# A change to a kernel

A Trainium2 kernel in raw Bass. Each change is traced through the code before it is run; then its result is given, and at the end why.

## The inputs

From the reference program:

~~~python
kernel_name = 'mk_flamingo_gated_d2_seqx_r4_040c79'
~~~

The reference program's inputs, by name, type and shape:

~~~text
x: float32 [2, 1024, 256]
ctx_768: float32 [2, 154, 192]
g_xattn: float32 [2]
g_ffn: float32 [2]
L0_xattn_Wq: float32 [256, 1024]
L0_xattn_Wk: float32 [192, 1024]
L0_xattn_Wv: float32 [192, 1024]
L0_xattn_Wo: float32 [1024, 256]
L0_xattn_bo: float32 [256]
L0_ffn_W1: float32 [8, 256, 1024]
L0_ffn_b1: float32 [8, 1024]
L0_ffn_W2: float32 [8, 512, 256]
L0_ffn_b2: float32 [8, 256]
L0_ffn_Wr: float32 [256, 8]
L0_ffn_br: float32 [8]
L1_xattn_Wq: float32 [256, 1024]
L1_xattn_Wk: float32 [192, 1024]
L1_xattn_Wv: float32 [192, 1024]
L1_xattn_Wout: float32 [1024, 256]
L1_xattn_bout: float32 [256]
L1_ffn_cn_w1: float32 [256, 256]
L1_ffn_cn_b1: float32 [256]
L1_ffn_cn_w2: float32 [256, 128]
L1_ffn_cn_b2: float32 [128]
L1_ffn_cn_w3: float32 [128, 64]
L1_ffn_cn_b3: float32 [64]
L1_ffn_cn_w4: float32 [64, 1]
L1_ffn_cn_b4: float32 [1]
L1_ffn_gc_w1: float32 [256, 128]
L1_ffn_gc_b1: float32 [128]
L1_ffn_gc_w2: float32 [128, 64]
L1_ffn_gc_b2: float32 [64]
L1_ffn_gc_w3: float32 [64, 1]
L1_ffn_gc_b3: float32 [1]
L1_ffn_adaptive_range: float32 [1]
~~~

## The kernel

This version passes the check below. Parts that the changes do not touch are left out, as marked.

~~~python
from contextlib import ExitStack
import numpy as np
import concourse.bass as bass
from concourse import mybir
F32 = mybir.dt.float32
F32R = mybir.dt.float32r
U32 = mybir.dt.uint32
ALU = mybir.AluOpType
ACT = mybir.ActivationFunctionType
AX = mybir.AxisListType
P = 128
EPS = 1e-5
class Attention:
    def __init__(self, index, heads_per_step, keys, remainder_width, scale, bodies):
        self.index = index
# ... lines 16 to 22 left out
        self.scale = scale
# ... lines 24 to 26 left out
def flamingo(nc, t_in, out):
    B, S, D = t_in["x"].shape
    T = B * S
    NT = T // P
    DK = D // P
# ... lines 32 to 34 left out
    INNER = t_in["L0_xattn_Wq"].shape[1]
    NC = INNER // P
# ... lines 37 to 45 left out
    STEPS = 4 * NT
    TOP = 2
    SLOTS = (TOP * T + E * (P - 1)) // P
    assert SLOTS % 2 == 1
    with ExitStack() as ctx:
        def sb(name, shape, dt=F32):
            return ctx.enter_context(nc.sbuf_tensor(name, shape, dt))
        sems = {}
        def sem(name):
            if name not in sems:
                sems[name] = ctx.enter_context(nc.semaphore(name))
            return sems[name]
        banks = ctx.enter_context(nc.psum_tensor("banks", [P, 8, 512], F32))
        x = sb("x", [P, NT, D])
        ident = sb("ident", [P, P])
# ... lines 61 to 65 left out
        zero_eps = sb("zero_eps", [P, 2])
        minus_half = sb("minus_half", [P, NT])
        rstd = sb("rstd", [P, NT])
        xn = sb("xn", [P, D])
        x_biased = sb("x_biased", [P, 2, D])
        xT = sb("xT", [P, 2, DK, P])
        gated_bo = sb("gated_bo", [P, D])
        ctxT = sb("ctxT", [CK, 2, KEYS])
        ctx_rem1 = sb("ctx_rem1", [CK, 2, P])
        BLK = 4 * P
        NB = T // BLK
        CYCLES = 3
        ones = sb("ones", [P, P])
        before = sb("before", [P, P])
        def split_parts(offset, **shapes):
            with ExitStack() as place:
                if offset:
                    place.enter_context(nc.sbuf_tensor("before_" + "_".join(shapes), [P, offset], F32))
                return [place.enter_context(nc.sbuf_tensor(n, shape, F32R)) for n, shape in shapes.items()]
        KW = KEYS + 2
        oT_high, oT_low = split_parts(NT * D, oT_high=[P, 2, NC, P], oT_low=[P, 2, NC, P])
        K_low, Wo_low = split_parts(E * DK * H2 - NC * (KW + D), K_low=[P, NC, KW], Wo_low=[P, NC, D])
        w1_region = sb("W1", [P, E * DK * H2])
        W1 = w1_region[:].rearrange("p (e k n) -> p e k n", e=E, k=DK)
        class Region:
            def __init__(self, name, size):
                self.buffer, self.at = sb(name, [P, size]), 0
            def part(self, n, pattern="p n -> p n", rows=P, dt=F32, **dims):
                view = self.buffer[0:rows, self.at:self.at + n]
                self.at += n
                if dt != F32:
                    view = view.bitcast(dt)
                return view.rearrange(pattern, **dims) if dims else view
        A_SIZE = 2 * NC * 308 + 2 * NC * 3 * P + 6 * 640 + 4 * NC * P
        Wo_high, = split_parts(NC * KW, Wo_high=[P, NC, D])
        K_high, = split_parts(2 * NC * 308 + NC * 3 * P, K_high=[P, NC, KW])
        oT0_high, = split_parts(A_SIZE - 2 * NC * P, oT0_high=[P, 2, NC, P])
        q_high, q_low = split_parts(A_SIZE - 4 * NC * P, q_high=[P, 2, NC, P], q_low=[P, 2, NC, P])
        reg_a = Region("region_a", A_SIZE)
        K0 = reg_a.part(2 * NC * 308, "p (b c n) -> p b c n", b=2, c=NC)
        V = reg_a.part(2 * NC * 3 * P, "p (b c i n) -> p b c i n", b=2, c=NC, i=3)
        probs = reg_a.part(2 * 640, "p (r n) -> p r n", r=2)
        normed = reg_a.part(2 * 640, "p (r n) -> p r n", r=2)
        probsT = reg_a.part(2 * 640, "p (r n) -> p r n", r=2)
        q = reg_a.part(2 * NC * P, "p (r c n) -> p r c n", r=2, c=NC)
        oT = reg_a.part(2 * NC * P, "p (r c n) -> p r c n", r=2, c=NC)
        ctx_rem = oT.rearrange("p r c n -> p (r c n)")[0:CK, 0:4 * P].rearrange("p (k b n) -> p k b n", k=2, b=2)
        ctx_rows = probsT.rearrange("p r n -> p (r n)")[:, 0:3 * DC].rearrange("p (r d) -> p r d", r=3)
        K1 = K0.rearrange("p b c n -> p (b c n)")[:, 0:NC * KW].rearrange("p (c n) -> p c n", c=NC)
        reg_a.at = 0
        b1 = reg_a.part(E * H2, "p (e n) -> p e n", e=E)
        W2 = reg_a.part(E * HK * D, "p (e k n) -> p e k n", e=E, k=HK)
        b2 = reg_a.part(E * D, "p (e n) -> p e n", e=E)
        reg_a.at = 0
        h1T = reg_a.part(NB * 2 * BLK, "p (j m n) -> p j m n", j=NB, m=2)
        h2T = reg_a.part(NB * BLK, "p (j n) -> p j n", j=NB)
        h3T = reg_a.part(NB * BLK, "p (j n) -> p j n", j=NB)
        twist = reg_a.part(4 * D * NB, "p (t d) -> p t d", d=D)
        Wo0_high, Wo0_low = split_parts(0, Wo0_high=[P, NC, D], Wo0_low=[P, NC, D])
        oT0_low, = split_parts(6 * INNER, oT0_low=[P, 2, NC, P])
        oT_parts = ((oT0_high, oT0_low), (oT_high, oT_low))
        Wo_parts = ((Wo0_high, Wo0_low), (Wo_high, Wo_low))
        reg_b = Region("region_b", 8704)
        Wk = reg_b.part(2 * INNER, "p (k n) -> p k n", rows=CK, k=2)
        Wv = reg_b.part(2 * INNER, "p (k n) -> p k n", rows=CK, k=2)
        Wq = reg_b.part(DK * INNER, "p (k n) -> p k n", k=DK)
        Wo = reg_b.part(NC * D, "p (c n) -> p c n", c=NC)
        reg_b.at = 0
        xn_all = reg_b.part(NT * D, "p (t d) -> p t d", t=NT)
        xg = reg_b.part(2 * D, "p (r d) -> p r d", r=2)
        xgT = reg_b.part(2 * D, "p (r k n) -> p r k n", r=2, k=DK)
        y_slot = reg_b.part(2 * D, "p (r d) -> p r d", r=2)
        a_act = reg_b.part(2 * H, "p (r n) -> p r n", r=2)
        g_act = reg_b.part(2 * H, "p (r n) -> p r n", r=2)
        xeT = reg_b.buffer[:, reg_b.at - 4 * H:reg_b.at - 4 * H + 4 * D].rearrange("p (r k n) -> p r k n", r=4, k=DK)
        actT = reg_b.part(2 * H, "p (r k n) -> p r k n", r=2, k=HK)
        F16 = mybir.dt.float16
        reg_b.at = NT * D
        in_row = reg_b.part(TOP * NT * P // 2, "p (q m) -> p q m", dt=F16, q=TOP * NT)
        numbered = reg_b.part(TOP * NT * SLOTS // 2, "p (q j) -> p q j", dt=F16, q=TOP * NT)
        in_tile = reg_b.part(TOP * NT * SLOTS, "p (q j) -> p q j", q=TOP * NT)
        reg_b.at = 6 * INNER + NC * D
        iota_s = reg_b.part(SLOTS)
        slot_start = reg_b.part(SLOTS)
        iota_row = reg_b.part(P)
        token_id = reg_b.part(NT)
        at = [0]
        def late(n, pattern="p n -> p n", rows=P, **dims):
            view = w1_region[0:rows, at[0]:at[0] + n]
            at[0] += n
            return view.rearrange(pattern, **dims) if dims else view
        cur = late(NT * D, "p (t d) -> p t d", t=NT)
        assert at[0] == NT * D
        curT = late(NB * DK * BLK, "p (j k n) -> p j k n", j=NB, k=DK)
        cw1 = late(DK * 256, "p (k n) -> p k n", k=DK)
        cw2 = late(2 * 128, "p (k n) -> p k n", k=2)
        cw3, cw4 = late(64), late(1, rows=64)
        cb1, cb2, cb3, cb4 = late(2), late(1), late(1, rows=64), late(1)
        gw1 = late(DK * 128, "p (k n) -> p k n", k=DK)
        gw2, gw3 = late(64), late(1, rows=64)
        gb1, gb2, gb3 = late(1), late(1, rows=64), late(1)
        reach = late(1)
        gw3_wide = late(P, rows=64)
        mean_sb = late(4, "p (k b) -> p k b", k=DK)
        g1, g2, g3 = late(2), late(2, rows=64), late(2)
        half_b4, half_gb3 = late(1), late(1)
        slope = late(2)
        level = late(4, "p (q b) -> p q b", q=2)
        level_part = late(2)
        gelu_table = late(1)
        block_sum = late(DK * NB, "p (k j) -> p k j", k=DK)
        mean_sum = late(4, "p (k b) -> p k b", k=DK)
        tf = late(NT)
        y_pair = late(4 * D, "p (r i d) -> p r i d", r=2, i=2)
        coef = late(NT * 4, "p (t q) -> p t q", t=NT)
        assert at[0] <= E * DK * H2 - NC * (KW + D)
        Wr = sb("Wr", [P, DK, E])
# ... lines 183 to 210 left out
        xn_rows = nc.dram_tensor("xn_rows", [T, D], F32, kind="Internal").ap()
        y_slots = nc.dram_tensor("y_slots", [SLOTS * P, D], F32, kind="Internal").ap()
# ... lines 213 to 219 left out
        kmean = sb("kmean", [P, NC])
        scores = banks[:, 0:4, :].rearrange("p (r u) n -> p r u n", r=2)
        probsT_ps = banks[:, 4:6, :].rearrange("p u n -> p (u n)")
        o_ps = banks[:, 6, :]
        misc_ps = banks[:, 7, :]
# ... lines 225 to 228 left out
        def load_keys_values(eng, layer):
            for w, dst, name in (("Wk", Wk, "wk_in"), ("Wv", Wv, "wv_in")):
                src = t_in[f"L{layer}_xattn_{w}"].rearrange("(k p) n -> p k n", p=CK)
                eng.dma_start(dst, src).then_inc(sem(name), 16)
# ... lines 233 to 238 left out
        def kv_units(L):
            units = [("k", c, 0) for c in range(NC)]
# ... lines 241 to 248 left out
        def kv_bank(n):
            return banks[:, n % 4] if n < NC else banks[:, 4 + (n - NC) % 3]
        def pe_kv(pe, L, kinds):
            base = KV0 * L.index
            pe.wait_ge(sem("wk_in"), 16 * (L.index + 1))
            for n, (kind, a, half) in enumerate(kv_units(L)):
                if kind not in kinds:
                    continue
                if n == NC:
                    pe.wait_ge(sem("wv_in"), 16 * (L.index + 1))
                    pe.wait_ge(sem("rem_ready"), 2)
                if n >= (4 if n < NC else NC + 3):
                    pe.wait_ge(sem("kv_sb"), base + n - (3 if n < NC else 2))
                bank = kv_bank(n)
                for k in range(2):
                    if kind == "k":
                        o, l, r = bank[:, 0:KEYS], Wk[:, k, a * P:(a + 1) * P], ctxT[:, k, :]
                    else:
                        r = Wv[:, k, half * 512:(half + 1) * 512]
                        start = a * (NKEY if L.index == 0 else P)
                        l = ctxT[:, k, start:start + P] if kind == "v" else (
# ... lines 270 to 273 left out
        def dve_kv(dve, L, kinds, halves=range(NC)):
            base = KV0 * L.index
            for n, (kind, a, half) in enumerate(kv_units(L)):
                if kind not in kinds or a not in halves:
# ... lines 278 to 280 left out
                if kind == "k" and L.index == 0:
                    for i in range(2):
                        rows = slice(64 * i, 64 * i + 64)
                        last = dve.tensor_scalar_mul(K0[rows, :, a, i * NKEY:(i + 1) * NKEY],
                                                     bank[rows, 0:KEYS].rearrange("p (b n) -> p b n", b=2), L.scale)
                elif kind == "k":
                    last = dve.tensor_scalar(K1[:, a, 0:KEYS], bank[:, 0:KEYS], L.scale, 0.0, ALU.mult, ALU.add,
                                             accum_out=kmean[:, a:a + 1])
                elif kind == "v" and L.index == 0:
# ... lines 290 to 293 left out
                elif kind == "v":
# ... lines 295 to 306 left out
        def bodies(eng, L, emit):
            for first, end, peeled, before, batch, after in L.bodies:
                if peeled:
                    emit(first, first == 0, end == NT // 2, before, batch, after)
                else:
                    with eng.Fori(first, end) as i:
# ... lines 313 to 326 left out
        def pe_transpose_x(pe, src):
            for k in range(DK):
                mm = pe.transpose(misc_ps[:, k * P:(k + 1) * P], src[:, k * P:(k + 1) * P], ident[:])
            mm.then_inc(sem("xt_ps"), 1)
        def pe_q(pe, r, half):
            for c in range(4):
                for k in range(DK):
                    mm = pe.matmul(misc_ps[:, c * P:(c + 1) * P], Wq[:, k, (4 * half + c) * P:(4 * half + c + 1) * P],
                                   xT[:, r, k, :], start=(k == 0), stop=(k == DK - 1))
            mm.then_inc(sem("q_ps"), 1)
        def pe_probsT(pe, L, g):
            for m in range(5):
                mm = pe.transpose(probsT_ps[:, m * P:(m + 1) * P], normed[:, g % 2, m * P:(m + 1) * P], ident[:])
# ... lines 340 to 347 left out
        def pe_out(pe, L, r):
            for c in range(NC):
                mm = pe_split(pe, misc_ps[:, 0:D], [part[:, r, c, :] for part in oT_parts[L.index]],
                              [part[:, c, :] for part in Wo_parts[L.index]], c == 0, c == NC - 1)
            mm.then_inc(sem("y_ps"), 1)
        def pe_attention(pe, L):
            t0, s0 = NT * L.index, STEPS * L.index
# ... lines 355 to 362 left out
            pe.wait_ge(sem("kv_sb"), KV0 * L.index + NC)
# ... lines 364 to 368 left out
            def emit(i, first, last, before, batch, after):
                for r in range(2):
                    t = 2 * i + r
                    t_first, t_last = first and r == 0, last and r == 1
                    for g in range(4):
                        s = 4 * t + g
                        if not (t_last and g == 3):
# ... lines 376 to 378 left out
                            elif gn == 2:
# ... lines 380 to 390 left out
                        if g == 0 and not t_last:
                            pe.wait_ge(sem("q_sb"), 2 * (t0 + t) + 2)
                            if not first:
# ... lines 394 to 402 left out
                        if g == 3 and not t_first:
# ... lines 404 to 407 left out
                            pe.wait_ge(sem("o_sb"), s0 + 4 * t)
                            if first:
                                pe.wait_ge(sem("Wo_split"), 2 + L.index)
                            pe_out(pe, L, 1 - r)
                        if not (t_first and g < 2):
                            pe.wait_ge(sem("pt_sb_act"), s0 + s - 1)
                            pe.wait_ge(sem("pt_sb_dve"), s0 + s - 1)
                            if not (t_first and g == 2):
                                pe.wait_ge(sem("o_sb"), s0 + s - 2)
                            pe_pv(pe, (g - 2) % 4, before if (g < 2 and r == 0) else batch)
            bodies(pe, L, emit)
            pe.wait_ge(sem("p_norm"), s0 + STEPS)
            pe.wait_ge(sem("pt_sb_act"), s0 + STEPS - 1)
# ... lines 421 to 426 stand in the diff
                pe_pv(pe, s % 4, L.bodies[-1][4])
            pe.wait_ge(sem("o_sb"), s0 + STEPS)
            pe.wait_ge(sem("y_done"), t0 + NT - 1)
            pe_out(pe, L, 1)
        def stats_of(dve, t, which, slot=None):
            into = stats[:, t, :] if slot is None else loop_stats[:, slot, :]
            dve.bn_stats(into, tile_of(x, t)).then_inc(sem(f"stats_{which}"), 1)
        def aggregate(dve, t, which, count, signal=True, slot=None):
            if count is not None:
                dve.wait_ge(sem(f"stats_{which}"), count)
            into = mean_var[:, t] if slot is None else moments[:, slot]
            a = dve.bn_aggr(into, stats[:, t, :] if slot is None else loop_stats[:, slot, :])
            if signal:
                a.then_inc(sem(f"var_{which}"), 1)
        def pool_rstd(pool, t, n, which, count, slot=None):
            at = slice(t, t + n) if isinstance(t, int) else bass.ds(t, n)
            source = mean_var[:, at] if slot is None else moments[:, slot:slot + 1]
            pool.wait_ge(sem(f"var_{which}"), count)
            pool.tensor_tensor(mean_var[:, at], source, zero_eps[:, :].unsqueeze(1).broadcast_to([P, n, 2]), ALU.add)\
                .then_inc(sem(f"shift_{which}"), 1)
            pool.wait_ge(sem(f"shift_{which}"), count)
            pool.tensor_tensor(rstd[:, at], mean_var[:, at, 1], minus_half[:, 0:n], ALU.pow)\
# ... lines 449 to 467 left out
        def dve_attention(dve, L):
            t0, s0 = NT * L.index, STEPS * L.index
# ... lines 470 to 493 left out
            if L.index == 1:
                dve.wait_ge(sem("kv_sb"), KV0 + NC)
# ... lines 496 to 538 left out
            def evacuate_o(s, g, r):
                high, low = oT_parts[L.index]
                dve.wait_ge(sem("o_high"), s0 + s + 1)
                part = slice(2 * g, 2 * g + 2)
                dve.tensor_tensor(low[:, r, part, :], o_ps[:, 0:2 * P].rearrange("p (u n) -> p u n", u=2),
                                  high[:, r, part, :].bitcast(F32), ALU.subtract).then_inc(sem("o_sb"), 1)
            def add_y(t, r):
                dve.wait_ge(sem("y_ps"), t0 + t + 1)
                dve.wait_ge(sem("xb_ready"), t0 + t + 1)
                dve.scalar_tensor_tensor(tile_of(x, t), misc_ps[:, 0:D], gates[:, L.index:L.index + 1],
                                         x_biased[:, r, :], ALU.mult, ALU.add).then_inc(sem("y_done"), 1)
            def emit(i, first, last, before, batch, after):
                for r in range(2):
                    t = 2 * i + r
                    t_first, t_last = first and r == 0, last and r == 1
                    for g in range(4):
                        s = 4 * t + g
                        mixing = L.index == 1 and (not isinstance(t, int) or t + 4 < NT)
                        if g == 0 and not first:
                            dve.wait_ge(sem("y_done"), t0 + t - 1)
                        if g == 2 and not first:
# ... lines 560 to 570 left out
                        if not (t_first and g < 3):
                            evacuate_o(s - 3, (g - 3) % 4, r if g == 3 else 1 - r)
# ... lines 573 to 576 left out
                        if g == 0 and not first:
# ... lines 578 to 587 left out
                        if g == 2 and not first:
# ... lines 589 to 601 left out
            evacuate_o(STEPS - 3, 1, 1)
            evacuate_probsT(STEPS - 1, 1)
            evacuate_o(STEPS - 2, 2, 1)
            evacuate_o(STEPS - 1, 3, 1)
# ... lines 606 to 611 left out
        def act_attention(act, L):
            t0, s0 = NT * L.index, STEPS * L.index
            def evacuate_xT(t, r):
                act.wait_ge(sem("xt_ps"), t0 + t + 1)
                act.copy(xT[:, r], misc_ps[:, 0:D].rearrange("p (k n) -> p k n", k=DK)).then_inc(sem("xt_sb"), 1)
            def evacuate_probsT(s, parity):
                act.wait_ge(sem("pt_ps"), s0 + s + 1)
                act.copy(probsT[:, parity, 512:640], probsT_ps[:, 512:640]).then_inc(sem("pt_sb_act"), 1)
            def evacuate_q(t, r, half):
                act.wait_ge(sem("q_ps"), 2 * (t0 + t) + half + 1)
                into = q if L.index == 0 else q_high
                act.copy(into[:, r, 4 * half:4 * half + 4, :],
                         misc_ps.rearrange("p (c n) -> p c n", c=4)).then_inc(sem("q_sb" if L.index == 0 else "q_high"), 1)
            def evacuate_o(s, g, r):
                act.wait_ge(sem("o_ps"), s0 + s + 1)
                act.copy(oT_parts[L.index][0][:, r, 2 * g:2 * g + 2, :],
                         o_ps[:, 0:2 * P].rearrange("p (u n) -> p u n", u=2)).then_inc(sem("o_high"), 1)
            def exponentials(g, s):
                act.wait_ge(sem("bias_ready"), s0 + s + 1)
                bias = negmax if L.index == 0 else bias1
                pr = probs[:, g % 2, :].rearrange("p (j n) -> p j n", j=L.hs)
                for j in range(L.hs):
                    u, i = (j // 2, j % 2) if L.index == 0 else (j, 0)
                    e = act.activation(pr[:, j, 0:L.keys], scores[:, g % 2, u, i * L.keys:(i + 1) * L.keys], ACT.Exp,
                                       bias=bias[:, g % 2, j:j + 1], accum_out=sums[:, g % 2, j:j + 1])
                e.then_inc(sem("p_exp"), 1)
            if L.index == 1:
                act.wait_ge(sem("kmean_done"), 1)
                act.copy(K_high[:], K1[:]).then_inc(sem("K_high"), 1)
                act.wait_ge(sem("wo_in"), 32)
                act.copy(Wo_high[:], Wo[:]).then_inc(sem("Wo_high"), 1)
# ... lines 643 to 647 left out
            if L.index == 0:
                act.wait_ge(sem("kv_ps"), NC)
                act.wait_ge(sem("wo_in"), 16)
                act.copy(Wo0_high[:], Wo[:]).then_inc(sem("Wo_high"), 1)
            def emit(i, first, last, before, batch, after):
                for r in range(2):
                    t = 2 * i + r
                    t_first, t_last = first and r == 0, last and r == 1
                    for g in range(4):
                        s = 4 * t + g
                        if not (t_last and g == 3):
                            if not (t_first and g == 0):
                                act.wait_ge(sem("p_norm"), s0 + s)
                            exponentials((g + 1) % 4, s + 1)
                        if not (t_first and g == 0):
                            evacuate_probsT(s - 1, (g - 1) % 2)
                        if not t_last:
                            if g == 0:
                                evacuate_xT(t + 1, 1 - r)
                            if g == 1:
                                evacuate_q(t + 1, 1 - r, 0)
                            if g == 2:
                                evacuate_q(t + 1, 1 - r, 1)
# ... lines 671 to 679 stand in the diff
            else:
                now = slot[:, :, bass.ds(t, 1)].rearrange("p c a -> p (c a)")
            if reused is not None:
                pool.wait_ge(sem("mixed"), reused if not isinstance(reused, int) else t - 1)
            pool.tensor_copy(slot_now[:, r, :], now).then_inc(sem("slot_now_ready"), 1)
        def gather(pool, t, r):
            for c in range(TOP):
                pool.indirect_dma_start(out=y_pair[:, r, c, :], out_offset=None, in_=y_slots,
                                        in_offset=bass.IndirectOffsetOnAxis(ap=slot_now[:, r, c:c + 1], axis=0))\
                    .then_inc(sem(f"gathered{r}"), 16)
        def pool_attention(pool, L):
            t0, s0 = NT * L.index, STEPS * L.index
            def emit(i, first, last, before, batch, after):
                for r in range(2):
                    t = 2 * i + r
                    for g in range(4):
# ... lines 696 to 700 left out
                        if not (first and r == 0 and g < 2):
# ... lines 702 to 710 left out
                        if L.index == 0 and first and r == 0 and g < 2:
                            pool.wait_ge(sem("Wo_high"), 1)
                            pool.wait_ge(sem("kv_ps"), KV0)
                            part = slice(g * NC // 2, (g + 1) * NC // 2)
# ... lines 715 to 722 left out
                        if g == 3 and not first:
                            pool_rstd(pool, t - 2, 1, "out", OUT * L.index + t - 1, slot=r)
                        if g == 2:
                            pool.wait_ge(sem("xn_ready"), t0 + t + 1)
                            if not first:
# ... lines 728 to 730 left out
            if L.index == 0:
# ... lines 732 to 735 left out
                pool.tensor_tensor(gated_bo[:], gated_bo[:], gates[:, 0:1].broadcast_to([P, D]), ALU.mult)\
# ... lines 737 to 739 left out
            else:
                pool.wait_ge(sem("bo_in"), 32)
                pool.tensor_tensor(gated_bo[:], gated_bo[:], gates[:, 1:2].broadcast_to([P, D]), ALU.mult)\
# ... lines 743 to 749 left out
        def pe_routing(pe):
            pe.wait_ge(sem("wr_in"), 32)
            pe.wait_ge(sem("y_done"), NT)
            for n in range(NT + 3):
                if n < NT:
# ... lines 755 to 757 left out
                    for k in range(DK):
                        mm = pe.transpose(banks[:, n % 4, k * P:(k + 1) * P], xn_all[:, n, k * P:(k + 1) * P], ident[:])
                    mm.then_inc(sem("xet_ps"), 1)
                if n >= 3:
                    t = n - 3
                    pe.wait_ge(sem("xet_sb"), t + 1)
                    for k in range(DK):
                        mm = pe.matmul(misc_ps[:, t * E:(t + 1) * E], xeT[:, t % 4, k, :], Wr[:, k, :],
                                       start=(k == 0), stop=(k == DK - 1), skip_group_check=True)
                    mm.then_inc(sem("logit_ps"), 1)
            pe.wait_ge(sem("either_ready"), 1)
            pe.matmul(banks[:, 4, 0:NT * E], before[:], either.rearrange("p t e -> p (t e)"), start=True, stop=True)
            pe.matmul(banks[:, 5, 0:NT * E], ones[:], either.rearrange("p t e -> p (t e)"), start=True, stop=True)\
                .then_inc(sem("rank_ps"), 1)
            for n in range(TOP * NT):
# ... lines 773 to 775 left out
                mm = pe.matmul(banks[:, 6, 0:SLOTS], in_row[:, n, :], numbered[:, n, :], start=(n == 0),
# ... lines 777 to 784 left out
        def dve_routing(dve):
# ... lines 786 to 794 left out
            dve.wait_ge(sem("logit_ps"), NT)
# ... lines 796 to 811 left out
            link(dve.tensor_copy(totals[:], banks[:, 5, 0:NT * E].rearrange("p (t e) -> p t e", t=NT)))
# ... lines 813 to 825 left out
            link(dve.tensor_tensor(place[:], place_i[:], banks[:, 4, 0:NT * E].rearrange("p (t e) -> p t e", t=NT), ALU.add))
# ... lines 827 to 844 left out
            dve.tensor_copy(token_of[:], banks[:, 6, 0:SLOTS]).then_inc(sem("token_ready"), 1)
# ... lines 846 to 850 left out
        def act_routing(act):
            for t in range(NT):
                act.wait_ge(sem("xet_ps"), t + 1)
                if t >= 4:
                    act.wait_ge(sem("logit_ps"), t - 3)
                act.copy(xeT[:, t % 4], banks[:, t % 4, 0:D].rearrange("p (k n) -> p k n", k=DK)).then_inc(sem("xet_sb"), 1)
            act.wait_ge(sem("margin_ready"), 1)
            act.activation(weight[:, 1, :], weight[:, 0, :], ACT.Exp).then_inc(sem("margin_exp"), 1)
        def slot_bodies(eng, emit):
            emit(0)
            with eng.Fori(1, SLOTS // 2 - 1) as i:
                emit(i)
            emit(SLOTS // 2 - 1)
            emit(SLOTS // 2)
        def is_tile(j):
            return not isinstance(j, int) or j < SLOTS
        def body_tiles(i):
            return [(2 * i + r, r) for r in range(2) if is_tile(2 * i + r)]
        def owner_of(eng, j):
            return eng.value_load(owner[0:1, j:j + 1] if isinstance(j, int) else owner[0:1, bass.ds(j, 1)],
                                  min_val=0, max_val=E - 1)
# ... lines 872 to 884 stand in the diff
            pe.wait_ge(sem("owner_ready"), 1)
            pe.wait_ge(sem("token_ready"), 1)
            def turn_x(j, i, r):
                pe.wait_ge(sem(f"xg_in{r}"), 16 * (i + 1))
                for k in range(DK):
                    mm = pe.transpose(misc_ps[:, k * P:(k + 1) * P], xg[:, r, k * P:(k + 1) * P], ident[:])
                mm.then_inc(sem("xgt_ps"), 1)
            def hidden(e, r, part):
                for k in range(DK):
                    w = W1[:, bass.ds(e, 1), k, part * H:(part + 1) * H].rearrange("p a n -> p (a n)")
                    mm = pe.matmul(banks[:, 2 * r + part, :], xgT[:, r, k, :], w, start=(k == 0), stop=(k == DK - 1))
                mm.then_inc(sem("hg_ps" if part else "ha_ps"), 1)
            turn_x(0, 0, 0)
# ... lines 898 to 903 left out
            def emit(i):
                first = isinstance(i, int) and i == 0
                for j, r in body_tiles(i):
                    final = not is_tile(j + 1)
                    if not final:
                        e_next = owner_of(pe, j + 1)
                        pe.wait_ge(sem("xgt_sb"), j + 2)
                        if not (first and r == 0):
# ... lines 912 to 914 left out
                    if not first:
                        pe.wait_ge(sem("at_sb"), j - 1)
                    for k in range(HK):
                        mm = pe.transpose(banks[:, 4 + r, k * P:(k + 1) * P], a_act[:, r, k * P:(k + 1) * P], ident[:])
                    mm.then_inc(sem("at_ps"), 1)
                    if not final:
                        if not (first and r == 0):
# ... lines 922 to 927 left out
                    if not (first and r == 0):
                        pe.wait_ge(sem("ey_sb"), j)
                    for k in range(HK):
                        w = W2[:, bass.ds(e, 1), k, :].rearrange("p a n -> p (a n)")
                        mm = pe.matmul(o_ps[:, 0:D], actT[:, r, k, :], w, start=(k == 0), stop=(k == HK - 1))
                    mm.then_inc(sem("ey_ps"), 1)
            slot_bodies(pe, emit)
        def act_experts(act):
            def evacuate_x(j, r):
                act.wait_ge(sem("xgt_ps"), j + 1)
                act.copy(xgT[:, r], misc_ps[:, 0:D].rearrange("p (k n) -> p k n", k=DK)).then_inc(sem("xgt_sb"), 1)
# ... lines 939 to 944 left out
            def emit(i):
                first = isinstance(i, int) and i == 0
                for j, r in body_tiles(i):
                    act.wait_ge(sem("at_ps"), j + 1)
                    if not first:
                        act.wait_ge(sem("ey_ps"), j - 1)
                    act.copy(actT[:, r], banks[:, 4 + r, :].rearrange("p (k n) -> p k n", k=HK)).then_inc(sem("at_sb"), 1)
# ... lines 952 to 956 left out
        def dve_experts(dve):
            dve.wait_ge(sem("owner_ready"), 1)
            dve.wait_ge(sem("b12_in"), 32)
            def inputs(j, r, wait_free):
                e = owner_of(dve, j)
                for part, buf, ps, read in ((0, a_act, "ha_ps", "a_read"), (1, g_act, "hg_ps", "g_read")):
# ... lines 963 to 968 left out
                    dve.tensor_tensor(buf[:, r, :], banks[:, 2 * r + part, :],
# ... lines 970 to 972 left out
            def emit(i):
                first = isinstance(i, int) and i == 0
                for j, r in body_tiles(i):
                    if is_tile(j + 1):
                        inputs(j + 1, 1 - r, not (first and r == 0))
                    e = owner_of(dve, j)
                    dve.wait_ge(sem("ey_ps"), j + 1)
                    if not first:
                        dve.wait_ge(sem(f"ey_out{r}"), 16 * i)
                    dve.tensor_tensor(y_slot[:, r], o_ps[:, 0:D], b2[:, bass.ds(e, 1), :].rearrange("p a n -> p (a n)"),
                                      ALU.add).then_inc(sem("ey_sb"), 1)
            slot_bodies(dve, emit)
        def pool_experts(pool):
# ... lines 986 to 1000 left out
            def emit(i):
                first = isinstance(i, int) and i == 0
# ... lines 1003 to 1015 left out
        def load_coupling(eng):
# ... lines 1017 to 1019 left out
            ld(cw1, t_in[n + "cn_w1"].rearrange("(k p) n -> p k n", p=P))
            ld(cw2, t_in[n + "cn_w2"].rearrange("(k p) n -> p k n", p=P))
            ld(cw3, t_in[n + "cn_w3"])
            ld(cw4, t_in[n + "cn_w4"])
            ld(gw1, t_in[n + "gc_w1"].rearrange("(k p) n -> p k n", p=P))
            ld(gw2, t_in[n + "gc_w2"])
            ld(gw3, t_in[n + "gc_w3"])
            for m in range(2):
                ld(cb1[:, m:m + 1], t_in[n + "cn_b1"][m * P:(m + 1) * P].unsqueeze(1))
            for dst, src in ((cb2, "cn_b2"), (cb3, "cn_b3"), (gb1, "gc_b1"), (gb2, "gc_b2")):
                ld(dst, t_in[n + src].unsqueeze(1))
            for dst, src in ((cb4, "cn_b4"), (gb3, "gc_b3"), (reach, "adaptive_range")):
                ld(dst, t_in[n + src].partition_broadcast(P))
        LOADS = 16
# ... lines 1034 to 1039 stand in the diff
                emit(c)
            emit(CYCLES - 1)
        def is_first(c):
# ... lines 1043 to 1080 stand in the diff
                    pe.wait_ge(sem("mean_sb"), 1)
                    for k in range(DK):
                        mm = pe.matmul(o, gw1[:, k, :], mean_sb[:, k, :], start=(k == 0), stop=(k == DK - 1))
                elif n == 1:
                    pe.wait_ge(sem("g_sb"), 1)
                    mm = pe.matmul(o[0:64], gw2, g1, start=True, stop=True)
                else:
                    pe.wait_ge(sem("g_sb"), 2)
                    pe.wait_ge(sem("gw3_wide_ready"), 1)
                    mm = pe.matmul(o, gw3_wide, g2, start=True, stop=True)
# ... lines 1091 to 1106 stand in the diff
                dst, rows, bias = ((g1, P, gb1), (g2, 64, gb2), (g3, P, half_gb3))[n]
                src = banks[0:rows, 2 * NB - 1, 2 * n:2 * n + 2]
                act.wait_ge(sem("g_ps"), n + 1)
                if n < 2:
# ... lines 1111 to 1146 stand in the diff
                              ALU.subtract, ALU.mult).then_inc(sem("cur_first"), 1)
        def dve_coupling(dve):
            dve.wait_ge(sem("rstd_out"), 2 * OUT)
            for t in (NT - 3, NT - 2, NT - 1):
                first_cur(dve, t)
            dve.wait_ge(sem("coupling_in"), 16 * LOADS)
            dve.tensor_scalar_mul(half_b4, cb4, 0.5)
            dve.tensor_scalar_mul(half_gb3, gb3, 0.5).then_inc(sem("halves_ready"), 1)
            dve.tensor_scalar_mul(slope[:, 0:1], reach, 0.3)
            dve.tensor_scalar_mul(slope[:, 1:2], reach, -0.3)
            dve.tensor_copy(gw3_wide, gw3.broadcast_to([64, P])).then_inc(sem("gw3_wide_ready"), 1)
            dve.wait_ge(sem("turn_sb"), NB)
            sums_of = block_sum.rearrange("p k (b j) -> p k b j", b=B)
            dve.tensor_reduce(mean_sum, sums_of, AX.X, ALU.add).then_inc(sem("level_step"), 1)
# ... lines 1161 to 1168 left out
            def coefficients(j, c):
                b = j // (NB // B)
                tiles = slice(4 * j, 4 * j + 4)
                dve.wait_ge(sem("tf_ready"), NB * c + j + 1)
                t2 = tf[:, tiles].unsqueeze(2).broadcast_to([P, 4, 2])
# ... lines 1174 to 1178 left out
            def update(j, c):
                tiles = slice(4 * j, 4 * j + 4)
                dve.wait_ge(sem("twist_ready"), NB * c + j + 1)
                dve.tensor_tensor(cur[:, tiles, :], cur[:, tiles, :], twisted(j), ALU.add)\
                    .then_inc(sem("cur_ready"), 1)
# ... lines 1184 to 1187 left out
            def last_twist(j):
                dve.wait_ge(sem("coef_ready"), NB * (CYCLES - 1) + j + 1)
                twist_half(dve, j, 1).then_inc(sem("half_twisted"), 1)
                dve.wait_ge(sem("half_twisted"), j + 1)
                dve.wait_ge(sem("twist_ready"), NB * (CYCLES - 1) + j + 1)
                dve.wait_ge(sem("x_partial"), j + 1)
                gain(j, twisted(j), "x_final")
            def emit(c):
                if is_last(c):
                    for j in range(NB):
                        dve.wait_ge(sem("cur_ready"), NB * (c - 1) + j + 1)
                        gain(j, cur[:, 4 * j:4 * j + 4, :], "x_partial")
                    for j in range(NB):
# ... lines 1201 to 1208 left out
                for j in range(1, NB):
                    update(j, c)
            cycles(dve, emit)
        def twist_half(eng, j, h):
            tiles = slice(4 * j, 4 * j + 4)
            src = slice(128, 256) if h == 0 else slice(0, 128)
            return eng.tensor_tensor(
                twist[:, tiles, h * 128:(h + 1) * 128].rearrange("p t (s n) -> p t s n", s=2),
                cur[:, tiles, src].rearrange("p t (s n) -> p t s n", s=2),
                coef[:, tiles, 2 * h:2 * h + 2].unsqueeze(3).broadcast_to([P, 4, 2, 64]), ALU.mult)
        def pool_coupling(pool):
            def emit(c):
                for j in range(NB):
                    pool.wait_ge(sem("coef_ready"), NB * c + j + 1)
# ... lines 1223 to 1228 left out
        def _(sp):
            xs = t_in["x"].rearrange("b s d -> (b s) d").rearrange("(t p) d -> p t d", p=P)
            c2 = t_in["ctx_768"].rearrange("b s d -> (b s) d")
            sp.dma_start(ctx_rows[:, 0:2], c2[0:256].rearrange("(r p) d -> p r d", p=P)).then_inc(sem("ctx_in"), 16)
            sp.dma_start(ctx_rows[0:KEYS - 256, 2], c2[256:KEYS]).then_inc(sem("ctx_in"), 16)
            sp.dma_start(x[:, 0:4], xs[:, 0:4]).then_inc(sem("x_first"), 16)
            load_keys_values(sp, 0)
            for name, g in (("g_xattn", 0), ("g_ffn", 2)):
                sp.dma_start(gates[:, g:g + 2], t_in[name].partition_broadcast(P)).then_inc(sem("gates_in"), 16)
            load_attention(sp, 0)
            sp.dma_start(x[:, 4:NT], xs[:, 4:NT]).then_inc(sem("x_rest"), 16)
            sp.dma_start(Wr[:], t_in["L0_ffn_Wr"].rearrange("(k p) e -> p k e", p=P)).then_inc(sem("wr_in"), 16)
            sp.dma_start(br[:], t_in["L0_ffn_br"].partition_broadcast(P)).then_inc(sem("wr_in"), 16)
            sp.dma_start(W1, t_in["L0_ffn_W1"].rearrange("e (k p) n -> p e k n", p=P)).then_inc(sem("w1_in"), 16)
            sp.wait_ge(sem("xe_ready"), NT)
            sp.dma_start(xn_rows.rearrange("(t p) d -> p t d", p=P), xn_all).then_inc(sem("xn_stored"), 16)
            sp.dma_start(b1[:], t_in["L0_ffn_b1"].rearrange("e n -> (e n)").partition_broadcast(P)
                         .rearrange("p (e n) -> p e n", e=E)).then_inc(sem("b12_in"), 16)
            sp.dma_start(b2[:], t_in["L0_ffn_b2"].rearrange("e n -> (e n)").partition_broadcast(P)
                         .rearrange("p (e n) -> p e n", e=E)).then_inc(sem("b12_in"), 16)
            sp.dma_start(W2[:], t_in["L0_ffn_W2"].rearrange("e (k p) n -> p e k n", p=P)).then_inc(sem("w2_in"), 16)
            sp_experts(sp)
            for r in range(2):
                sp.wait_ge(sem(f"ey_out{r}"), 16 * ((SLOTS + 1 - r) // 2))
            load_attention(sp, 1)
            sp.wait_ge(sem("mixed"), 4)
            load_coupling(sp)
            outs = out.rearrange("b s d -> (b s) d").rearrange("(t p) d -> p t d", p=P)
            for j in range(NB):
                sp.wait_ge(sem("x_final"), j + 1)
                sp.dma_start(outs[:, 4 * j:4 * j + 4], x[:, 4 * j:4 * j + 4]).then_inc(sem("stored"), 16)
            sp.wait_ge(sem("stored"), 16 * NB)
        @block.gpsimd
        def _(pool):
            pool.memset(ident[:], 0.0).then_inc(sem("ident_zero"), 1)
# ... lines 1264 to 1274 left out
            pool.memset(zero_eps[:, 0:1], 0.0)
            pool.memset(zero_eps[:, 1:2], EPS)
# ... lines 1277 to 1280 left out
            pool.affine_select(out=ident[:], in_=ident[:], compare_op=ALU.not_equal, fill=1.0, base=0,
# ... lines 1282 to 1303 left out
        def _(act):
            act.wait_ge(sem("gates_in"), 32)
            act.activation(gates[:], gates[:], ACT.Tanh).then_inc(sem("gates_ready"), 1)
# ... lines 1307 to 1312 left out
        def _(dve):
            dve.wait_ge(sem("ctxT_ps"), 1)
            dve.tensor_copy(ctxT[:, :, :], banks[0:CK, 0:2, 0:KEYS]).then_inc(sem("ctxT_ready"), 1)
# ... lines 1316 to 1333 left out
        def _(pe):
            pe.wait_ge(sem("ctx_in"), 32)
            pe.wait_ge(sem("ident_ready"), 1)
            for k in range(2):
                for r in range(3):
                    n = P if r < 2 else KEYS - 256
                    mm = pe.transpose(banks[0:CK, k, r * P:r * P + n], ctx_rows[0:n, r, k * CK:(k + 1) * CK],
                                      ident[0:n, 0:n])
# ... lines 1342 to 1353 left out
def kernel(**inputs):
# ... lines 1355 to 1358 left out
    for name in _INS:
        a = np.ascontiguousarray(inputs[name])
        arrays[f"in_{name}"] = a
        aps[name] = nc.dram_tensor(f"in_{name}", a.shape, mybir.dt.from_np(a.dtype), kind="ExternalInput").ap()
    shape = arrays["in_x"].shape
    out = nc.dram_tensor("out", shape, F32, kind="ExternalOutput").ap()
# ... lines 1365 to 1367 left out
~~~

## The check

Each version is built for the chip and then run in the instruction-level simulator with its race detector on. The run must end, and the outputs must be finite and agree with the reference within bounds. A version can fail by a data race, a semaphore race, a deadlock, NaN or inf, wrong values, a read of memory that it has not written, or a refusal by the build. The simulator fills memory that was never written with NaN and refuses most reads of bytes that still belong to an earlier tile.

## Change 1, to the kernel above

~~~diff
--- before.py
+++ after.py
@@ -421,6 +421,8 @@
             pe.wait_ge(sem("pt_sb_dve"), s0 + STEPS - 1)
             pe_probsT(pe, L, 3)
             for s in (STEPS - 2, STEPS - 1):
+                if L.index == 1:
+                    pe_stage(pe, *EARLY[s - (STEPS - 2)], 0)
                 pe.wait_ge(sem("pt_sb_act"), s0 + s + 1)
                 pe.wait_ge(sem("pt_sb_dve"), s0 + s + 1)
                 pe.wait_ge(sem("o_sb"), s0 + s)
@@ -671,9 +673,13 @@
                         if not (t_first and g < 2):
                             evacuate_o(s - 2, (g - 2) % 4, r if g >= 2 else 1 - r)
             bodies(act, L, emit)
+            if L.index == 1:
+                act.activation(gelu_table, zero_eps[:, 0:1], ACT.Gelu)
             evacuate_probsT(STEPS - 1, 1)
-            evacuate_o(STEPS - 2, 2, 1)
-            evacuate_o(STEPS - 1, 3, 1)
+            for n in range(2):
+                if L.index == 1:
+                    act_stage(act, *EARLY[n], 0)
+                evacuate_o(STEPS - 2 + n, 2 + n, 1)
         def slots_now(pool, t, r, reused):
             if isinstance(t, int):
                 now = slot[:, :, t]
@@ -872,13 +878,13 @@
         def sp_experts(sp):
             ys = y_slots.rearrange("(j p) d -> p j d", p=P)
             sp.wait_ge(sem("xn_stored"), 16)
-            sp.wait_ge(sem("logit_ps"), NT)
-            load_keys_values(sp, 1)
             def emit(i):
                 first = isinstance(i, int) and i == 0
                 for j, r in body_tiles(i):
                     sp.wait_ge(sem("ey_sb"), j + 1)
                     sp.dma_start(tile_of(ys, j), y_slot[:, r]).then_inc(sem(f"ey_out{r}"), 16)
+                    if first and r == 0:
+                        load_keys_values(sp, 1)
             slot_bodies(sp, emit)
         def pe_experts(pe):
             pe.wait_ge(sem("w1_in"), 16)
@@ -1034,6 +1040,9 @@
         ORDER = [("turn", 0), ("turn", 1), ("l1", 0), ("turn", 2), ("l1", 1), ("turn", 3), ("l2", 0), ("l1", 2),
                  ("l2", 1), ("l3", 0), ("l1", 3), ("l2", 2), ("l3", 1), ("l4", 0), ("l2", 3), ("l3", 2), ("l4", 1),
                  ("l3", 3), ("l4", 2), ("l4", 3)]
+        EARLY = [("turn", 0), ("turn", 1)]
+        FIRST_ORDER = [("turn", 2), ("l1", 0), ("l1", 1), ("turn", 3)] + \
+            [stage for stage in ORDER if stage[0] != "turn" and stage not in (("l1", 0), ("l1", 1))]
         def cycles(eng, emit):
             emit(0)
             with eng.Fori(1, CYCLES - 1) as c:
@@ -1043,38 +1052,38 @@
             return isinstance(c, int) and c == 0
         def is_last(c):
             return isinstance(c, int) and c == CYCLES - 1
+        def pe_stage(pe, kind, j, c):
+            if kind == "turn":
+                if is_first(c):
+                    pe.wait_ge(sem("cur_first"), 4 * j + 4)
+                else:
+                    pe.wait_ge(sem("cur_ready"), NB * (c - 1) + j + 1)
+                for k in range(DK):
+                    for t in range(4):
+                        mm = pe.transpose(banks[:, 2 * j + k, t * P:(t + 1) * P],
+                                          cur[:, 4 * j + t, k * P:(k + 1) * P], ident[:])
+                mm.then_inc(sem("turn_ps"), 1)
+            elif kind == "l1":
+                pe.wait_ge(sem("turn_sb"), NB * c + j + 1)
+                for m in range(2):
+                    for k in range(DK):
+                        mm = pe.matmul(banks[:, 2 * j + m, :], cw1[:, k, m * P:(m + 1) * P], curT[:, j, k, :],
+                                       start=(k == 0), stop=(k == DK - 1))
+                mm.then_inc(sem("l1_ps"), 1)
+            elif kind == "l2":
+                pe.wait_ge(sem("l1_sb"), NB * c + j + 1)
+                for k in range(2):
+                    mm = pe.matmul(banks[:, 2 * j, :], cw2[:, k, :], h1T[:, j, k, :], start=(k == 0), stop=(k == 1))
+                mm.then_inc(sem("l2_ps"), 1)
+            elif kind == "l3":
+                pe.wait_ge(sem("l2_sb"), NB * c + j + 1)
+                pe.matmul(banks[0:64, 2 * j + 1, :], cw3, h2T[:, j, :], start=True, stop=True).then_inc(sem("l3_ps"), 1)
+            else:
+                pe.wait_ge(sem("l3_sb"), NB * c + j + 1)
+                for t in range(4):
+                    mm = pe.matmul(banks[:, 2 * j, t:t + 1], h3T[0:64, j, t * P:(t + 1) * P], cw4, start=True, stop=True)
+                mm.then_inc(sem("l4_ps"), 1)
         def pe_coupling(pe):
-            def stage(kind, j, c):
-                if kind == "turn":
-                    if is_first(c):
-                        pe.wait_ge(sem("cur_first"), 4 * j + 4)
-                    else:
-                        pe.wait_ge(sem("cur_ready"), NB * (c - 1) + j + 1)
-                    for k in range(DK):
-                        for t in range(4):
-                            mm = pe.transpose(banks[:, 2 * j + k, t * P:(t + 1) * P],
-                                              cur[:, 4 * j + t, k * P:(k + 1) * P], ident[:])
-                    mm.then_inc(sem("turn_ps"), 1)
-                elif kind == "l1":
-                    pe.wait_ge(sem("turn_sb"), NB * c + j + 1)
-                    for m in range(2):
-                        for k in range(DK):
-                            mm = pe.matmul(banks[:, 2 * j + m, :], cw1[:, k, m * P:(m + 1) * P], curT[:, j, k, :],
-                                           start=(k == 0), stop=(k == DK - 1))
-                    mm.then_inc(sem("l1_ps"), 1)
-                elif kind == "l2":
-                    pe.wait_ge(sem("l1_sb"), NB * c + j + 1)
-                    for k in range(2):
-                        mm = pe.matmul(banks[:, 2 * j, :], cw2[:, k, :], h1T[:, j, k, :], start=(k == 0), stop=(k == 1))
-                    mm.then_inc(sem("l2_ps"), 1)
-                elif kind == "l3":
-                    pe.wait_ge(sem("l2_sb"), NB * c + j + 1)
-                    pe.matmul(banks[0:64, 2 * j + 1, :], cw3, h2T[:, j, :], start=True, stop=True).then_inc(sem("l3_ps"), 1)
-                else:
-                    pe.wait_ge(sem("l3_sb"), NB * c + j + 1)
-                    for t in range(4):
-                        mm = pe.matmul(banks[:, 2 * j, t:t + 1], h3T[0:64, j, t * P:(t + 1) * P], cw4, start=True, stop=True)
-                    mm.then_inc(sem("l4_ps"), 1)
             def global_layer(n):
                 o = banks[:, 2 * NB - 1, 2 * n:2 * n + 2]
                 if n == 0:
@@ -1091,16 +1100,40 @@
                 mm.then_inc(sem("g_ps"), 1)
             pe.wait_ge(sem("coupling_in"), 16 * LOADS)
             def emit(c):
-                for kind, j in ORDER:
+                for kind, j in (FIRST_ORDER if is_first(c) else ORDER):
                     if is_first(c) and (kind, j) in AFTER:
                         global_layer(AFTER.index((kind, j)))
                     if is_first(c) and (kind, j) == ("l1", NB - 1):
                         pe.wait_ge(sem("g_sb"), 3)
-                    stage(kind, j, c)
+                    pe_stage(pe, kind, j, c)
             cycles(pe, emit)
         AFTER = [("l1", 2), ("l2", 1), ("l3", 0)]
+        def act_stage(act, kind, j, c):
+            if kind == "turn":
+                act.wait_ge(sem("turn_ps"), NB * c + j + 1)
+                if is_first(c):
+                    for k in range(DK):
+                        a = act.activation(curT[:, j, k, :], banks[:, 2 * j + k, :], ACT.Copy,
+                                           accum_out=block_sum[:, k, j:j + 1])
+                else:
+                    a = act.copy(curT[:, j], banks[:, 2 * j:2 * j + 2, :])
+                a.then_inc(sem("turn_sb"), 1)
+            elif kind == "l1":
+                act.wait_ge(sem("l1_ps"), NB * c + j + 1)
+                for m in range(2):
+                    a = act.activation(h1T[:, j, m, :], banks[:, 2 * j + m, :], ACT.Gelu, bias=cb1[:, m:m + 1])
+                a.then_inc(sem("l1_sb"), 1)
+            elif kind == "l2":
+                act.wait_ge(sem("l2_ps"), NB * c + j + 1)
+                act.activation(h2T[:, j, :], banks[:, 2 * j, :], ACT.Gelu, bias=cb2).then_inc(sem("l2_sb"), 1)
+            elif kind == "l3":
+                act.wait_ge(sem("l3_ps"), NB * c + j + 1)
+                act.activation(h3T[0:64, j, :], banks[0:64, 2 * j + 1, :], ACT.Gelu, bias=cb3).then_inc(sem("l3_sb"), 1)
+            else:
+                act.wait_ge(sem("l4_ps"), NB * c + j + 1)
+                act.activation(tf[:, 4 * j:4 * j + 4], banks[:, 2 * j, 0:4], ACT.Tanh, bias=half_b4,
+                               scale=0.5).then_inc(sem("tf_ready"), 1)
         def act_coupling(act):
-            act.activation(gelu_table, zero_eps[:, 0:1], ACT.Gelu)
             act.wait_ge(sem("coupling_in"), 16 * LOADS)
             act.wait_ge(sem("halves_ready"), 1)
             def global_layer(n):
@@ -1111,36 +1144,11 @@
                     act.activation(dst, src, ACT.Gelu, bias=bias).then_inc(sem("g_sb"), 1)
                 else:
                     act.activation(dst, src, ACT.Tanh, bias=bias, scale=0.5).then_inc(sem("g_sb"), 1)
-            def stage(kind, j, c):
-                if kind == "turn":
-                    act.wait_ge(sem("turn_ps"), NB * c + j + 1)
-                    if is_first(c):
-                        for k in range(DK):
-                            a = act.activation(curT[:, j, k, :], banks[:, 2 * j + k, :], ACT.Copy,
-                                               accum_out=block_sum[:, k, j:j + 1])
-                    else:
-                        a = act.copy(curT[:, j], banks[:, 2 * j:2 * j + 2, :])
-                    a.then_inc(sem("turn_sb"), 1)
-                elif kind == "l1":
-                    act.wait_ge(sem("l1_ps"), NB * c + j + 1)
-                    for m in range(2):
-                        a = act.activation(h1T[:, j, m, :], banks[:, 2 * j + m, :], ACT.Gelu, bias=cb1[:, m:m + 1])
-                    a.then_inc(sem("l1_sb"), 1)
-                elif kind == "l2":
-                    act.wait_ge(sem("l2_ps"), NB * c + j + 1)
-                    act.activation(h2T[:, j, :], banks[:, 2 * j, :], ACT.Gelu, bias=cb2).then_inc(sem("l2_sb"), 1)
-                elif kind == "l3":
-                    act.wait_ge(sem("l3_ps"), NB * c + j + 1)
-                    act.activation(h3T[0:64, j, :], banks[0:64, 2 * j + 1, :], ACT.Gelu, bias=cb3).then_inc(sem("l3_sb"), 1)
-                else:
-                    act.wait_ge(sem("l4_ps"), NB * c + j + 1)
-                    act.activation(tf[:, 4 * j:4 * j + 4], banks[:, 2 * j, 0:4], ACT.Tanh, bias=half_b4,
-                                   scale=0.5).then_inc(sem("tf_ready"), 1)
             def emit(c):
-                for kind, j in ORDER:
+                for kind, j in (FIRST_ORDER if is_first(c) else ORDER):
                     if is_first(c) and (kind, j) in AFTER:
                         global_layer(AFTER.index((kind, j)))
-                    stage(kind, j, c)
+                    act_stage(act, kind, j, c)
             cycles(act, emit)
         def first_cur(dve, t):
             dve.tensor_scalar(tile_of(cur, t), tile_of(x, t), column_of(mean_var[:, :, 0], t), column_of(rstd, t),
~~~

### Trace

1. Hunks in order.
- `pe_attention` tail: for layer 1, `pe_stage(pe, *EARLY[...], 0)` before the last two `pe_pv`; banks 0 to 3, `cur`, waits on `cur_first`, increments `turn_ps`.
- `act_attention` tail: layer 1 issues the Gelu on `gelu_table`, then `act_stage` before each of the last two `evacuate_o`; writes `curT`, `block_sum`, increments `turn_sb`.
- `sp_experts`: `load_keys_values(sp, 1)` moves after the first `ey_out` store; `wait_ge(sem("logit_ps"), NT)` goes. Touches `Wk`, `Wv`.
- `EARLY`, `FIRST_ORDER`: new lists.
- `stage` becomes `pe_stage` and `act_stage`, bodies unchanged; cycle 0 uses `FIRST_ORDER`; the Gelu leaves `act_coupling`.

2. Sizes. `slice(128, 256)` in `twist_half` and two transposes per tile give D = 256, DK = 2. `slice(2 * g, 2 * g + 2)` over four g gives NC = 8. The four turns of `ORDER` give NB = 4, so T = 2048, NT = 16, STEPS = 64. For layer 1, s0 = 64.

3. PE banks. Turn 0 writes banks 0 and 1, turn 1 banks 2 and 3. `scores = banks[:, 0:4, :]` lived there. Does an exponential still read them? `pe.wait_ge(sem("p_norm"), s0 + STEPS)` stands before the loop, and normalisation of step 63 follows its exponentials. The `p_norm` producer is left out, but its use before `exponentials` fits one count per step. Closed by that wait. `o_ps` (bank 6), `misc_ps` (7) and `probsT_ps` (4, 5) are untouched by turns 0 and 1.

4. `cur_first`. Turn 0 needs 4, turn 1 needs 8. DVE adds the last three tiles in `dve_coupling`, so the other thirteen come from earlier lines that are left out; a threshold of 8 is below 13. Nothing printed makes a cycle.

5. K/V load. `Wk` and `Wv` take words 0 to 4095 of `reg_b`, which is `xn_all` (NT * D = 4096). Readers are the PE routing transposes and the `xn_rows` store. The store is closed by `xn_stored`. The transposes lie ahead of the expert matmuls on PE, whose MATMULs complete in program order, as the Trainium skill's TensorE page states, and the new load follows `sp.wait_ge(sem("ey_sb"), 1)`, which comes after them. The dropped wait is covered.

6. `FIRST_ORDER` runs turn 2, l1 0, l1 1, turn 3, then l2 0, l1 2 and on. Turns still come in j order, so `turn_ps` and `turn_sb` count 1 to 4 properly. Global layer 0 sits before l1 2 and needs `mean_sb`, which needs `turn_sb` of 4: turn 3 is already past on both engines. PE and ACT use the same list. No deadlock appears there.

7. Where is `curT`? `late` hands out `w1_region`: `cur` takes words 0 to 4095, then `curT` takes NB * DK * BLK = 4 * 2 * 512 = 4096 words, 4096 to 8191, with 1024 words per j. So `curT[:, 0]` is 4096 to 5119 and `curT[:, 1]` is 5120 to 6143.

8. Who else owns those words? `oT_high, oT_low = split_parts(NT * D, oT_high=[P, 2, NC, P], ...)` places a 4096-word filler, then `oT_high` of 2 * 8 * 128 = 2048 words, and frees them; `w1_region` is then allocated at the same base. Hence `oT_high` is 4096 to 6143: r = 0 is 4096 to 5119, r = 1 is 5120 to 6143. `curT[:, 0]` equals `oT_high[:, 0]`, and `curT[:, 1]` equals `oT_high[:, 1]`. `oT_parts[1]` is `(oT_high, oT_low)`, the layer where the early stages run.

9. Is r = 0 free at turn 0? Tile 14's `pe_out(pe, L, 1 - r)` is issued at t = 15, g = 3, inside the bodies, before turn 0 on PE. ACT waits for `turn_ps` of 1, which follows that matmul in PE order. DVE's reads of `oT_high[:, 0]` precede `o_sb`, which that `pe_out` awaited. This one closes.

10. Is r = 1 free at turn 1? Tile 15 is r = 1, steps 60 to 63. ACT's tail order is: turn 0; `evacuate_o(62, 2, 1)`, writing `oT_high[:, 1, 4:6]`; turn 1, writing all of `curT[:, 1]`; `evacuate_o(63, 3, 1)`, writing `oT_high[:, 1, 6:8]`. The tile's final reader is `pe_out(pe, L, 1)` after `o_sb` of s0 + 64. So chunks 0 to 5 of tile 15 are overwritten by transposed `cur` before that matmul reads them.

11. Ordering with DVE. DVE's `evacuate_o(STEPS - 2, 2, 1)` waits `o_high` >= s0 + 63, then reads `high[:, 1, 4:6, :]`, words 5632 to 5887. ACT raises that count in its own `evacuate_o(62)`, and its next instructions write `curT[:, 1, 0, :]` (5120 to 5631) and `curT[:, 1, 1, :]` (5632 to 6143). Does a wait hold ACT for the DVE read? ACT waits only for `turn_ps` >= 2. PE issues turn 1 after `pe_pv(62)`, and the PE waits before it are `o_sb` >= s0 + 62, covering steps up to 61, and `cur_first` >= 8. PE's `o_sb` >= s0 + 63 comes after turn 1. Neither chain contains DVE's read for step 62, so a read and a write of 5632 to 5887 are unordered.

12. Remaining items. `block_sum` and `gelu_table` lie past 8192 in `w1_region`, below the `K_low` limit held by the assert; W1's expert readers are long done. The Copy with `accum_out` from PSUM is the same legal operand as formerly.

13. Weighing. The overlap of `curT[:, 1]` with `oT_high[:, 1]` gives at least two faults: an unordered ACT write against the DVE read for step 62, and corrupted partial products in tile 15's output projection. The second is certain; the first would be flagged by the race detector during the run, since no semaphore chain orders the pair. The forecast is a data race, with wrong values behind it.

Verdict before the run: it fails with a data race (chance of passing: 4 in 100).

### Result

The version failed with a data race.

~~~text
RaceCondition: Single-core race (core 0)
WRITE(W1) without proper synchronization with prior op READ(oT_high) which is DVE instruction #1201, but this WRITE is only synchronized with DVE instructions through #1199.
Prior Instruction I-4894 : DVE TensorTensor wait:S[o_high]>=127 out=[dt.float32r@oT_low_set+1536:[[2048, 128], [1, 256]]] in=[dt.float32@banks_set+3072:[[4096, 128], [1, 256]], dt.float32@oT_high_set+1536:[[2048, 128], [1, 256]]] op=AluOpType.subtract  update:S[o_sb]++1
Current Instruction I-2491 : ACT Activation out=[dt.float32@W1_set+5632:[[16384, 128], [1, 512]], dt.float32@W1_set+9509:[[16384, 128], [1, 1]]] in=[dt.float32@banks_set+1536:[[4096, 128], [1, 512]], 0, 1, 0] func=ActivationFunctionType.Copy  update:S[turn_sb]++1
~~~

## Trying a fix

Steps 10 and 11 found it: the ACT Copy at W1+5632 is curT[:, 1, 1, :], and DVE #1201 reads oT_high+1536, the same words, for step 62. Turn 1 needs a block whose readers are finished: oT_low[:, 0], words 6144 to 7167, last used by tile 14.

~~~diff
--- before.py
+++ after.py
@@ -1042,4 +1042,5 @@
                  ("l3", 3), ("l4", 2), ("l4", 3)]
         EARLY = [("turn", 0), ("turn", 1)]
+        CURT_AT = (0, 2, 1, 3)
         FIRST_ORDER = [("turn", 2), ("l1", 0), ("l1", 1), ("turn", 3)] + \
             [stage for stage in ORDER if stage[0] != "turn" and stage not in (("l1", 0), ("l1", 1))]
@@ -1068,5 +1069,5 @@
                 for m in range(2):
                     for k in range(DK):
-                        mm = pe.matmul(banks[:, 2 * j + m, :], cw1[:, k, m * P:(m + 1) * P], curT[:, j, k, :],
+                        mm = pe.matmul(banks[:, 2 * j + m, :], cw1[:, k, m * P:(m + 1) * P], curT[:, CURT_AT[j], k, :],
                                        start=(k == 0), stop=(k == DK - 1))
                 mm.then_inc(sem("l1_ps"), 1)
@@ -1114,8 +1115,8 @@
                 if is_first(c):
                     for k in range(DK):
-                        a = act.activation(curT[:, j, k, :], banks[:, 2 * j + k, :], ACT.Copy,
+                        a = act.activation(curT[:, CURT_AT[j], k, :], banks[:, 2 * j + k, :], ACT.Copy,
                                            accum_out=block_sum[:, k, j:j + 1])
                 else:
-                    a = act.copy(curT[:, j], banks[:, 2 * j:2 * j + 2, :])
+                    a = act.copy(curT[:, CURT_AT[j]], banks[:, 2 * j:2 * j + 2, :])
                 a.then_inc(sem("turn_sb"), 1)
             elif kind == "l1":
~~~

Turn 1 now writes the oT_low[:, 0] words, which tile 14's pe_out read before turn_ps reached 2. Turns 2 and 3 write the r = 1 halves after the last pe_out. Writer and reader share the same permutation, and no count or space total changes. Remaining risks are a left-out user of curT, and a semaphore race on cur_first or a later race that the first one hid. A pass is likely. Chance of passing: 87 in 100.

The patched version passed the check.

The run confirms that the race is gone with both early turns kept; the patched version was not run on a chip. The patch cures the fault: turn 1 has its own finished block, no wait was added and no part of the change is given up. The hunk for the later cycles' `act.copy` keeps the writer in step with the `l1` reader, and was not tested alone. That no left-out line uses `curT` was a guess, which the passing run supports.

## Why change 1 failed

The deciding rule is that two engines' accesses to the same bytes, at least one of them a write, need a semaphore chain between them, whatever names the buffers carry. It is in the code and the message.

In the earlier kernel the turns came after `pe_out(pe, L, 1)` on PE, so `turn_ps` covered every reader. A chip would be harmed: ACT's strict FIFO, by the Trainium skill's PSUM page, overwrites chunks 0 to 5 of tile 15 before `pe_out` reads them.

The trace in hindsight. The forecast was right. Steps 8 and 11 decided it: the overlay of `oT_high` on `curT`, and the missing `o_sb` >= s0 + 63.

Step 11 is false in "the PE waits before it are `o_sb` >= s0 + 62 ... and `cur_first` >= 8". PE also waits `p_norm` >= 128 and, for s = 62, `pt_sb_act` and `pt_sb_dve` >= 127. `pt_sb_dve` does not reach the read: DVE issues `evacuate_probsT(STEPS - 1, 1)` before its `evacuate_o(STEPS - 2, 2, 1)`.

Step 3's `p_norm` producer and step 4's thirteen `cur_first` counts rested on left-out lines. The second fault named, tile 15's overwritten chunks, was never seen in a run of its own; the patched version does not have it, since turn 1 no longer writes those words.

To carry over. When work is moved earlier in a kernel whose buffers share addresses, compute the word ranges of what it writes against every overlay, and check that a chain of waits, an explicit drain or, between two PE matmuls of one row tile, program order covers the last reads and writes of those words by every engine, not only the operands named.
